# A change to a kernel

A Trainium2 kernel in Tile for eight cores. Each change is traced through the code before it is run; then its result is given, and at the end why.

## The inputs

From the reference program:

~~~python
kernel_name = 'mk_prb_d2_jaxref_r8_d37282'
~~~

The reference program's inputs, by name, type and shape, before any split over the cores:

~~~text
L0_attn_x: bfloat16 [2, 512, 256]
L0_attn_wq_idx: bfloat16 [256, 2048]
L0_attn_wk_idx: bfloat16 [256, 128]
L0_attn_w_iw: bfloat16 [256, 16]
L0_attn_wq: bfloat16 [256, 2048]
L0_attn_wk: bfloat16 [256, 128]
L0_attn_wv: bfloat16 [256, 128]
L0_attn_wo: bfloat16 [2048, 256]
L0_ffn_w_router: bfloat16 [256, 8]
L0_ffn_w_gate: bfloat16 [8, 256, 512]
L0_ffn_w_up: bfloat16 [8, 256, 512]
L0_ffn_w_down: bfloat16 [8, 512, 256]
L1_attn_A_log: bfloat16 [256, 16]
L1_attn_D_skip: bfloat16 [256]
L1_attn_W_x: bfloat16 [256, 96]
L1_attn_W_dt: bfloat16 [64, 256]
L1_attn_b_dt: bfloat16 [256]
L1_ffn_w_gate: bfloat16 [256, 1024]
L1_ffn_w_up: bfloat16 [256, 1024]
L1_ffn_w_down: bfloat16 [1024, 256]
~~~

## The kernel

This version passes the check below.

~~~python
import numpy as np
import ml_dtypes
import concourse.bass as bass
import concourse.tile as tile
from concourse import mybir
F32 = mybir.dt.float32
BF = mybir.dt.bfloat16
H16 = mybir.dt.float16
ALU = mybir.AluOpType
ACTF = mybir.ActivationFunctionType
GRP = [list(range(8))]
NEG = -1.0e30
CAP = 56
def input_shard_spec():
    return {
        "L0_attn_x": ("core_a", None, None),
        "L1_attn_A_log": (("core_b", "hbm"), None),
        "L1_attn_W_dt": (None, ("core_b", "hbm")),
        "L1_attn_b_dt": (("core_b", "hbm"),),
    }
def _tables():
    p = np.arange(128)
    eye = np.eye(128, dtype=np.float32)
    cbf = np.concatenate([eye, NEG * eye], 1).astype(ml_dtypes.bfloat16)
    sumsel = (p[:, None] // 16 == np.arange(8)[None]).astype(np.float32)
    fold = (p[:, None] % 32 == np.arange(32)[None]).astype(np.float32)
    c16 = np.concatenate([eye, sumsel, fold], 1).astype(np.float16)
    grp = (p[:, None] // 32 == np.arange(4)[None]).astype(np.float32)
    eye = np.concatenate([eye, np.tile(fold, (1, 4)), grp], 1)
    j, r, i = np.meshgrid(np.arange(4), np.arange(4), np.arange(32), indexing="ij")
    key = (128 * j + 4 * i + r).reshape(-1)
    mask = np.stack([(key[None] > (4 * p + rr)[:, None]) for rr in range(4)]).astype(ml_dtypes.bfloat16)
    par = np.stack([np.broadcast_to(np.arange(2) == r % 2, (128, 2)) for r in range(4)]).astype(ml_dtypes.bfloat16)
    mask = np.concatenate([mask, par], 2)
    before = (p[:, None] < p[None]).astype(np.float32)
    slots = np.broadcast_to(np.arange(1, CAP + 1, dtype=np.float32), (128, CAP))
    disp = np.concatenate([before, slots], 1).astype(np.float16)
    ids = np.zeros((4, 128, 2, 2, 128), np.float16)
    for dg in range(4):
        for c in range(64):
            d = 64 * dg + c
            for th in range(2):
                ids[dg, d % 128, th, d // 128, 64 * th + c] = 1.0
    return cbf, c16, eye, mask, ids.reshape(4, 128, 512), disp
def kernel(tc, ins, outs):
    nc = tc.nc
    out = outs[0]
    v, s, g, t_, sy = nc.vector, nc.scalar, nc.gpsimd, nc.tensor, nc.sync
    cbf_d, c16_d, eye_d, mask_d, ids_d, disp_d = [nc.inline_tensor(a, name=f"tab{i}") for i, a in enumerate(_tables())]
    from contextlib import ExitStack, nullcontext
    with ExitStack() as st:
        W = st.enter_context(tc.sbuf_pool(name="w", bufs=1))
        A = st.enter_context(tc.sbuf_pool(name="a", bufs=1))
        R = st.enter_context(tc.sbuf_pool(name="rot", bufs=4))
        PS = st.enter_context(tc.psum_pool(name="ps", bufs=3))
        PM = st.enter_context(tc.psum_pool(name="pm", bufs=3))
        PA = st.enter_context(tc.psum_pool(name="pa", bufs=1))
        E = mybir.EngineType
        st.enter_context(tc.manual_schedule(engines={E.PE, E.Activation, E.DVE, E.SP}))
        chain = [None]
        nc_engines = mybir.ALL_ENGINES
        def pool(f):
            if chain[0] is None:
                chain[0] = f().ins
            else:
                with tc.issue_after(chain[0]):
                    r = f()
                chain[0] = r.ins
            return chain[0]
        def share(dst, src, stream, **pat):
            with tc.issue_after(chain[0]) if chain[0] is not None else nullcontext():
                with tc.collective(replica_groups=GRP, shared_outs=[dst], sems=1, stream=stream) as cc:
                    (sem,) = cc.sems
                    inc = cc.remote_dma_broadcast_einops(dst, src, remote_sem=sem, **pat)
                    chain[0] = [i for i in nc.cur_bb.bb.instructions[-40:] if isinstance(i, mybir.InstRemoteDMABroadcastHostgenTriggerAnt)][-1]
                    cc.wait_inc(sem, inc, acquire=[dst])
        def ps(name, shape=(128, 512), dt=F32):
            return PS.tile(list(shape), dt, name=name, tag="mm")
        def pm(name, shape=(128, 512), dt=F32):
            return PM.tile(list(shape), dt, name=name, tag="mo")
        def mm(o, l, r, start, stop, **k):
            return t_.matmul(o, lhsT=l, rhs=r, start=start, stop=stop, **k)
        def kpn(nm):
            return ins[nm][:, :].rearrange("(k p) n -> p k n", p=128)
        xball = W.tile([128, 4, 256], BF, name="xball")
        xsrc = ins["L0_attn_x"][0].rearrange("(p r) d -> p r d", r=4)
        sy.dma_start(out=xball[:, 0:2], in_=xsrc[:, 0:2])
        s.dma_start(out=xball[:, 2:4], in_=xsrc[:, 2:4])
        s.preload_act_table_set("natural_log_exp_and_others")
        r_v = v.snap(v.partition_id() % 4)
        eye32 = W.tile([128, 260], F32, name="eye32")
        s.dma_start(out=eye32[:], in_=eye_d[:, :])
        c16 = W.tile([128, 168], H16, name="c16")
        sy.dma_start(out=c16[:], in_=c16_d[:, :])
        wsm = W.tile([128, 2, 24], BF, name="wsm")
        s.dma_start(out=wsm[:, :, 0:16], in_=kpn("L0_attn_w_iw"))
        s.dma_start(out=wsm[:, :, 16:24], in_=kpn("L0_ffn_w_router"))
        wqi = W.tile([128, 2, 2048], BF, name="wqi")
        wkk = W.tile([128, 2, 384], BF, name="wkk")
        for q in range(4):
            sy.dma_start(out=wqi[:, :, q * 512:(q + 1) * 512], in_=kpn("L0_attn_wq_idx")[:, :, q * 512:(q + 1) * 512])
            if q == 1:
                sy.dma_start(out=wkk[:, :, 0:128], in_=kpn("L0_attn_wk_idx"))
        cbf = W.tile([128, 256], BF, name="cbf")
        sy.dma_start(out=cbf[:], in_=cbf_d[:, :])
        p_s = sy.snap(sy.partition_id())
        r_s = p_s % 4
        disp = W.tile([128, 128 + CAP], H16, name="disp")
        sy.dma_start(out=disp[:], in_=disp_d[:, :])
        c01p = W.tile([128, 514], BF, name="c01")
        c01 = c01p[:, 0:512]
        sy.dma_start(out=c01p[:], in_=mask_d[bass.ds(r_s, 1), :, :].squeeze(0))
        for q, nm in ((1, "L0_attn_wk"), (2, "L0_attn_wv")):
            sy.dma_start(out=wkk[:, :, q * 128:(q + 1) * 128], in_=kpn(nm))
        ident16 = c16[:, 0:128]
        identbf = cbf[:, 0:128]
        negid = cbf[:, 128:256]
        wxr = W.tile([128, 2, 2, 8, 16], BF, name="wxr")
        wxT = W.tile([64, 2, 128], BF, name="wxT")
        eps = W.tile([128, 1], F32, name="eps")
        zt = W.tile([128, 512], H16, name="zt")
        v.memset(zt[:], 0.0)
        v.memset(eps[:], 1e-5)
        ones = W.tile([128, 1], F32, name="ones")
        v.memset(ones[:], 1.0)
        def warm(n):
            o = ps("warm")
            for _ in range(n):
                mm(o[:], zt[:, 0:128], zt[:], True, True)
        warm(8)
        b4_t = t_.snap((t_.partition_id() // 4) * 4)
        pT = A.tile([128, 4, 4, 16, 32], BF, name="pT")
        vaug = A.tile([128, 4, 129], BF, name="vaug")
        wz = W.tile([128, 2, 2, 128], H16, name="wz")
        dmat = A.tile([128, 2, 256], H16, name="dmat")
        diag = A.tile([128, 4, 640], H16, name="diag")
        v.memset(diag[:], 0.0)
        def stats(src, mv):
            st6 = R.tile([128, 6], F32, name="st6", tag="st6")
            v.bn_stats(out=st6[:], in_=src)
            v.bn_aggr(out=mv, in_=st6[:])
        def rstd(var, n, nm):
            rs = R.tile([128, n], F32, name=nm + "r", tag=f"rs{n}")
            ve = R.tile([128, n], F32, name=nm + "e", tag=f"ve{n}")
            s.activation(ve[:], var, ACTF.Ln, bias=eps[:])
            s.activation(rs[:], ve[:], ACTF.Exp, scale=-0.5)
            return rs
        def norm(dst, src, mean, rs):
            v.tensor_scalar(out=dst, in0=src, scalar1=mean, scalar2=rs, op0=ALU.subtract, op1=ALU.mult)
        xo = A.tile([128, 256], BF, name="xo")
        xown = xball[:, bass.ds(r_v, 1), :].squeeze(1)
        mv1 = A.tile([128, 2], F32, name="mv1")
        stats(xown, mv1[:])
        rs1 = rstd(mv1[:, 1:2], 1, "ln1")
        mvb = A.tile([128, 4, 2], F32, name="mvb")
        rsb = []
        xn32 = A.tile([128, 256], F32, name="xn32")
        for q in range(2):
            for r in (2 * q, 2 * q + 1):
                stats(xball[:, r, :], mvb[:, r, :])
            if q == 0:
                rsb.append(rstd(mvb[:, 0:2, 1], 2, "lnb0"))
                norm(xn32[:], xown, mv1[:, 0:1], rs1[:])
        w32 = W.tile([128, 2, 24], F32, name="w32")
        v.tensor_copy(w32[:], wsm[:])
        tp = ps("tp", (128, 2, 128))
        for k in range(2):
            t_.transpose(tp[:, k, :], xn32[:, k * 128:(k + 1) * 128], eye32[:, 0:128])
        xnT = A.tile([128, 2, 128], H16, name="xnT")
        s.copy(out=xnT[:], in_=tp[:])
        xnT32 = A.tile([128, 2, 128], F32, name="xnT32")
        s.copy(out=xnT32[:], in_=tp[:])
        rsb.append(rstd(mvb[:, 2:4, 1], 2, "lnb1"))
        xnb = A.tile([128, 4, 256], H16, name="xnb")
        for r in range(4):
            norm(xnb[:, r, :], xball[:, r, :], mvb[:, r, 0:1], rsb[r // 2][:, r % 2:r % 2 + 1])
        def proj_mm(wt, q, nm, pool=None):
            o = (pool or ps)(nm)
            for hh in range(4):
                h = 4 * q + hh
                for k in range(2):
                    mm(o[:, hh * 128:(hh + 1) * 128], wt[:, k, h * 128:(h + 1) * 128], xnT[:, k, :], k == 0, k == 1)
            return o
        def evac(eng, dst, src):
            if eng == "s":
                s.copy(out=dst, in_=src)
            else:
                v.tensor_copy(dst, src)
        qiT = A.tile([128, 2048], H16, name="qiT")
        kiT = A.tile([128, 512], H16, name="kiT")
        def qi(q, eng):
            o = proj_mm(wqi, q, "qi", pm if q > 0 else ps)
            evac(
                eng,
                qiT[:, q * 512:(q + 1) * 512].rearrange("p (g h t) -> p g h t", g=4, h=4),
                o[:].rearrange("p (h g t) -> p g h t", h=4, g=4),
            )
        qi(0, "s")
        qi(1, "s")
        lg = PA.tile([128, 24], F32, name="lg", tag="pa0")
        for k in range(2):
            mm(lg[:], xnT32[:, k, :], w32[:, k, :], k == 0, k == 1)
        iw = A.tile([128, 24], F32, name="iw")
        v.tensor_copy(iw[:], lg[:])
        rw = A.tile([128, 16, 4], F32, name="rw")
        v.tensor_tensor(
            out=rw[:],
            in0=iw[:, 0:16].unsqueeze(2).broadcast_to([128, 16, 4]),
            in1=eye32[:, 256:260].unsqueeze(1).broadcast_to([128, 16, 4]),
            op=ALU.mult,
        )
        rt = iw[:, 16:24]
        mx = A.tile([128, 8], F32, name="mx")
        v.max(out=mx[:], in_=rt)
        ex = A.tile([128, 8], F32, name="ex")
        nmx = A.tile([128, 1], F32, name="nmx")
        xb = A.tile([128, 2, 512], H16, name="xb")
        for k in range(2):
            tq = ps("tq", (128, 4, 128), H16)
            for r in range(4):
                t_.transpose(tq[:, r, :], xnb[:, r, k * 128:(k + 1) * 128], ident16)
            dst = xb[:, k, :].rearrange("p (j r i) -> p r j i", j=4, r=4)
            src = tq[:].rearrange("p r (j i) -> p r j i", j=4)
            if k == 0:
                s.copy(out=dst, in_=src)
            else:
                v.tensor_copy(dst, src)
        v.tensor_scalar(out=nmx[:], in0=mx[:, 0:1], scalar1=-1.0, scalar2=None, op0=ALU.mult)
        o2 = proj_mm(wqi, 2, "qi", pm)
        evac("s", qiT[:, 1024:1536].rearrange("p (g h t) -> p g h t", g=4, h=4), o2[:].rearrange("p (h g t) -> p g h t", h=4, g=4))
        pw = PA.tile([128, 4, 4, 4], F32, name="pw", tag="pa1")
        mm(pw[:].rearrange("p q h g -> p (q h g)"), eye32[:, 128:256], rw[:].rearrange("p h g -> p (h g)"), True, True)
        pwm = A.tile([128, 4, 4, 4], F32, name="pwm")
        v.tensor_tensor(
            out=pwm[:].rearrange("p q h g -> p q g h"),
            in0=pw[:].rearrange("p q h g -> p q g h"),
            in1=eye32[:, 256:260].unsqueeze(1).unsqueeze(1).broadcast_to([128, 4, 4, 4]),
            op=ALU.mult,
        )
        iwp = A.tile([128, 4, 4], F32, name="iwp")
        v.tensor_reduce(out=iwp[:], in_=pwm[:].rearrange("p q h g -> p q g h"), axis=mybir.AxisListType.X, op=ALU.add)
        o = ps("ki")
        for k in range(2):
            mm(o[:], wkk[:, k, 0:128], xb[:, k, :], k == 0, k == 1)
        s.copy(out=kiT[:], in_=o[:])
        sel = A.tile([128, 8], H16, name="sel")
        v.tensor_scalar(out=sel[:], in0=rt, scalar1=mx[:, 1:2], scalar2=None, op0=ALU.is_ge)
        o3 = proj_mm(wqi, 3, "qi", pm)
        rk = PA.tile([128, 8], F32, name="rk", tag="pa1")
        mm(rk[:], disp[:, 0:128], sel[:], True, True)
        rkm = A.tile([128, 8], H16, name="rkm")
        v.scalar_tensor_tensor(out=rkm[:], in0=rk[:], scalar=1.0, in1=sel[:], op0=ALU.add, op1=ALU.mult)
        P = A.tile([128, 8, CAP], H16, name="P")
        v.tensor_tensor(
            out=P[:],
            in0=disp[:, 128:128 + CAP].unsqueeze(1).broadcast_to([128, 8, CAP]),
            in1=rkm[:].unsqueeze(2).broadcast_to([128, 8, CAP]),
            op=ALU.is_equal,
        )
        evac("s", qiT[:, 1536:2048].rearrange("p (g h t) -> p g h t", g=4, h=4), o3[:].rearrange("p (h g t) -> p g h t", h=4, g=4))
        exd = W.tile([128, 16, 8, 16], H16, name="exd")
        pool(lambda: g.tensor_copy(exd[:], ident16.rearrange("p (i d) -> p i d", d=8).unsqueeze(3).broadcast_to([128, 16, 8, 16])))
        wq = W.tile([128, 2, 2048], BF, name="wq")
        for q in range(4):
            sy.dma_start(out=wq[:, :, q * 512:(q + 1) * 512], in_=kpn("L0_attn_wq")[:, :, q * 512:(q + 1) * 512])
        wge = W.tile([128, 2, 512], BF, name="wge")
        sy.dma_start(out=wge[:], in_=ins["L0_ffn_w_gate"][bass.ds(p_s, 1), :, :].squeeze(0).rearrange("(k p) n -> p k n", p=128))
        wue = W.tile([128, 2, 512], BF, name="wue")
        sy.dma_start(out=wue[:], in_=ins["L0_ffn_w_up"][bass.ds(p_s, 1), :, :].squeeze(0).rearrange("(k p) n -> p k n", p=128))
        wde = W.tile([128, 4, 256], BF, name="wde")
        wo = W.tile([128, 16, 256], BF, name="wo")
        for q in range(4):
            pool(lambda: g.tensor_tensor(
                out=diag[:, q].rearrange("p (g c) -> p g c", g=4)[:, :, 0:32],
                in0=c16[:, 136:168].unsqueeze(1).broadcast_to([128, 4, 32]),
                in1=iwp[:, q].unsqueeze(2).broadcast_to([128, 4, 32]),
                op=ALU.mult,
            ))
        pool(lambda: g.memset(vaug[:, :, 128:129], 1.0))
        pool(lambda: g.memset(wz[:], 0.0))
        s.activation(ex[:], rt, ACTF.Exp, bias=nmx[:])
        xn16 = A.tile([128, 256], H16, name="xn16")
        pool(lambda: g.tensor_copy(xn16[:], xn32[:]))
        xdT = A.tile([128, 8, 2, CAP], H16, name="xdT")
        xall = A.tile([128, 8, 2 * CAP], H16, name="xall")
        def dispatch(k):
            o = pm("xd", (128, 8 * CAP))
            mm(o[:], xn16[:, k * 128:(k + 1) * 128], P[:].rearrange("p e s -> p (e s)"), True, True)
            s.copy(out=xdT[:, :, k, :], in_=o[:].rearrange("p (e s) -> p e s", e=8))
        kT = A.tile([128, 512], H16, name="kT")
        qT = A.tile([128, 2048], H16, name="qT")
        hT = A.tile([128, 4, 8 * CAP], BF, name="hT")
        v.tensor_copy(xo[:], xown)
        def qp(q, eng, pool=None):
            o = proj_mm(wq, q, "q", pool)
            evac(eng, qT[:, q * 512:(q + 1) * 512], o[:])
        ips = PA.tile([128, 512], F32, name="ips", tag="pa0")
        rls = {}
        banks = []
        for q in (0, 2):
            banks += [[(q, 3)], [(q, 0), (q, 2)], [(q, 1), (q + 1, 1)], [(q + 1, 0), (q + 1, 2)], [(q + 1, 3)]]
        def L(b):
            o = ps("L")
            off = 0
            for q, gt in banks[b]:
                n = 128 * gt + 128
                lq = qiT[:, (4 * q + gt) * 128:(4 * q + gt + 1) * 128]
                if b == 9:
                    o_ = pm("L2")
                    mm(o_[:, 256:512], lq, kiT[:, 256:512], True, True)
                    n = 256
                mm(o[:, off:off + n], lq, kiT[:, 0:n], True, True)
                off += n
            rl = R.tile([128, 512], H16, name="rl", tag="rl")
            if b == 9:
                rl2 = R.tile([128, 512], H16, name="rl2", tag="us")
                s.activation(rl[:, 0:256], o[:, 0:256], ACTF.Relu)
                v.tensor_scalar(out=rl2[:, 256:512], in0=o_[:, 256:512], scalar1=0.0, scalar2=None, op0=ALU.max)
                rls[10] = rl2
            elif b % 2 == 0:
                s.activation(rl[:], o[:], ACTF.Relu)
            else:
                v.tensor_scalar(out=rl[:], in0=o[:], scalar1=0.0, scalar2=None, op0=ALU.max)
            rls[b] = rl
        L(0)
        L(1)
        L(2)
        ov = pm("v")
        for j in range(4):
            for k in range(2):
                mm(ov[:, j * 128:(j + 1) * 128], xb[:, k, j * 128:(j + 1) * 128], wkk[:, k, 256:384], k == 0, k == 1)
        v.tensor_copy(vaug[:, :, 0:128], ov[:].rearrange("p (j d) -> p j d", j=4))
        mm(ips[:], negid, c01, True, False)
        for b in range(10):
            off = 0
            for q, gt in banks[b]:
                n = 128 * gt + 128
                for lo, hi in ((256, 512), (0, 256)) if b == 9 else ((0, n),):
                    mm(ips[:, lo:hi], diag[:, q, 128 * gt:128 * gt + 128], rls[10 if lo else b][:, off + lo:off + hi], False, b == 9 and lo == 0)
                off += n
            if b + 3 < 10:
                L(b + 3)
            if b == 1:
                comb = A.tile([128, 8], F32, name="comb")
                csum = A.tile([128, 1], F32, name="csum")
                crec = A.tile([128, 1], F32, name="crec")
                v.scalar_tensor_tensor(out=comb[:], in0=rt, scalar=mx[:, 1:2], in1=ex[:], op0=ALU.is_ge, op1=ALU.mult)
                v.tensor_reduce(out=csum[:], in_=comb[:], axis=mybir.AxisListType.X, op=ALU.add)
                v.reciprocal(out=crec[:], in_=csum[:])
                v.tensor_scalar(out=comb[:], in0=comb[:], scalar1=crec[:], scalar2=None, op0=ALU.mult)
                cw = A.tile([128, 2, 8], F32, name="cw")
                v.tensor_tensor(
                    out=cw[:],
                    in0=comb[:].unsqueeze(1).broadcast_to([128, 2, 8]),
                    in1=c01p[:, 512:514].unsqueeze(2).broadcast_to([128, 2, 8]),
                    op=ALU.mult,
                )
                dispatch(0)
            if b == 2:
                dispatch(1)
                share(xall[:], xdT[:].rearrange("p e k s -> p e (k s)"), "g1", rearrange="R p S f -> S p R f")
                Pc = A.tile([128, 8, 2, CAP], BF, name="Pc")
                for h in range(2):
                    pool(lambda: g.tensor_tensor(out=Pc[:, :, h, :], in0=P[:], in1=cw[:, h, :].unsqueeze(2).broadcast_to([128, 8, CAP]), op=ALU.mult))
                s.copy(out=wde[0:1, 0, 0:1], in_=xdT[0:1, 0, 1, 0:1])
                sy.dma_start(out=wde[:], in_=ins["L0_ffn_w_down"][bass.ds(p_s, 1), :, :].squeeze(0).rearrange("(k p) n -> p k n", p=128))
                for q in range(2):
                    sy.dma_start(out=wo[:, 8 * q:8 * q + 8, :], in_=ins["L0_attn_wo"][1024 * q:1024 * q + 1024, :].rearrange("(h p) n -> p h n", p=128))
                wx = W.tile([128, 2, 96], BF, name="wx")
                sy.dma_start(out=wx[:], in_=kpn("L1_attn_W_x"))
                wdt = W.tile([64, 64], BF, name="wdt")
                sy.dma_start(out=wdt[:], in_=ins["L1_attn_W_dt"][:, :])
                bdt = W.tile([128, 1], BF, name="bdt")
                for q in range(2):
                    sy.dma_start(out=bdt[q * 64:(q + 1) * 64, :], in_=ins["L1_attn_b_dt"][:].unsqueeze(1))
                alog = W.tile([128, 8], BF, name="alog")
                dsk = W.tile([128, 2], BF, name="dsk")
                with nc.allow_non_contiguous_dma(reason="tiny tables"):
                    sy.dma_start(out=alog[:], in_=ins["L1_attn_A_log"][:, :].rearrange("(i d) n -> (d n) i", i=8))
                    sy.dma_start(out=dsk[:], in_=ins["L1_attn_D_skip"][:].rearrange("(k p) -> p k", p=128))
                wg2 = W.tile([128, 2, 1024], BF, name="wg2")
                sy.dma_start(out=wg2[:], in_=kpn("L1_ffn_w_gate"))
                wu2 = W.tile([128, 2, 1024], BF, name="wu2")
                sy.dma_start(out=wu2[:], in_=kpn("L1_ffn_w_up"))
                ids = W.tile([128, 2, 2, 128], H16, name="ids")
                sy.dma_start(out=ids[:], in_=ids_d[bass.ds(r_s, 1), :, :].squeeze(0).rearrange("p (h k n) -> p h k n", h=2, k=2))
                wd2 = W.tile([128, 2, 4, 256], BF, name="wd2")
                sy.dma_start(out=wd2[:], in_=ins["L1_ffn_w_down"][:, :].rearrange("(h p j) n -> p h j n", p=128, j=4))
        m8 = A.tile([128, 4, 8], F32, name="m8")
        wk0 = A.tile([128, 512], F32, name="wk0")
        wk1 = A.tile([128, 512], F32, name="wk1")
        cur = ips
        for q in range(4):
            v.max(out=m8[:, q, :], in_=cur[:])
            if q < 3:
                nxt = wk0 if q % 2 == 0 else wk1
                v.match_replace(out=nxt[:], in_to_replace=m8[:, q, :], in_values=cur[:], imm_value=-3.0e38)
                cur = nxt
        m01 = A.tile([128, 512], BF, name="m01")
        v.scalar_tensor_tensor(out=m01[:], in0=ips[:], scalar=m8[:, 3, 7:8], in1=c01, op0=ALU.is_ge, op1=ALU.is_gt)
        s.preload_act_table_set("silu_and_others")
        def unit(ht, direct):
            og = pm("eg", (128, 8 * CAP))
            ou = pm("eu", (128, 8 * CAP))
            for o, wt in ((og, wge), (ou, wue)):
                for k in range(2):
                    mm(
                        o[:].rearrange("p (r s) -> p r s", r=8),
                        wt[:, k, ht * 128:(ht + 1) * 128],
                        xall[:, :, k * CAP:(k + 1) * CAP],
                        k == 0,
                        k == 1,
                    )
            sg = R.tile([128, 8 * CAP], BF, name="sg", tag="hh")
            s.activation(sg[:], og[:], ACTF.Silu)
            dst = hT[:, ht, :]
            if direct is None:
                return lambda: v.tensor_tensor(out=dst, in0=ou[:], in1=sg[:], op=ALU.mult)
            if direct:
                v.tensor_tensor(out=dst, in0=ou[:], in1=sg[:], op=ALU.mult)
            else:
                us = R.tile([128, 8 * CAP], BF, name="eus", tag="us")
                s.copy(out=us[:], in_=ou[:])
                pool(lambda: g.tensor_tensor(out=dst, in0=us[:], in1=sg[:], op=ALU.mult))
        scale = float(128 ** -0.5)
        qv = qT[:].rearrange("p (h t) -> p h t", h=16)
        ys = A.tile([2 * CAP, 8, 256], BF, name="ys")
        def S(j, h0, nh):
            n = 128 - 32 * j
            o = ps("S")
            ov = o[:, 0:nh * n].rearrange("p (h t) -> p h t", h=nh)
            mm(ov, kT[:, j * 128:(j + 1) * 128], qv[:, h0:h0 + nh, 32 * j:128], True, True)
            s.activation(pT[:, j, j:4, h0:h0 + nh, :], ov.rearrange("p h (g t) -> p g h t", t=32), ACTF.Exp, scale=scale)
        def keep(j, h0, nh, eng):
            pv = pT[:, j, j:4, h0:h0 + nh, :]
            mv = mT[:, j, 32 * j:128].rearrange("p (g t) -> p g t", t=32)
            eng.tensor_tensor(out=pv, in0=pv, in1=mv.unsqueeze(2).broadcast_to([128, 4 - j, nh, 32]), op=ALU.mult)
        ysv = ys[:].rearrange("p (q h) f -> p q h f", h=2)
        eys = {}
        def down_mm(q, lo, hi):
            if lo == 0:
                eys[q] = pm("ey", (2 * CAP, 2, 256))
            for x in range(lo, hi):
                hh, ht = divmod(x, 4)
                pr = 2 * q + hh
                mm(eys[q][:, hh, :], hT[:, ht, pr * 2 * CAP:(pr + 1) * 2 * CAP], wde[:, ht, :], ht == 0, ht == 3)
        def down_out(q):
            o = eys[q]
            s.copy(out=ysv[:, 2 * q:2 * q + 2, 0, :], in_=o[:])
            pool(lambda: g.tensor_copy(ysv[:, 2 * q:2 * q + 2, 1, :], ysv[:, 2 * q:2 * q + 2, 0, :]))
        PcT = A.tile([2 * CAP, 8, 128], BF, name="PcT")
        def combine():
            o = ps("pt", (2 * CAP, 8, 128), BF)
            for e in range(8):
                t_.transpose(o[:, e, :], Pc[:, e].rearrange("p h s -> p (h s)"), identbf)
            s.copy(out=PcT[:], in_=o[:])
        on = A.tile([128, 16, 128], BF, name="on")
        rden = A.tile([128, 16], F32, name="rden")
        oT = A.tile([128, 16, 128], BF, name="oT")
        x1p = PA.tile([128, 256], F32, name="x1p", tag="pa0")
        def PV(h0, nh, act=False):
            o = pm("o", (128, 3, 129))
            for hh in range(nh):
                q, gt = divmod(h0 + hh, 4)
                for j in range(gt + 1):
                    mm(o[:, hh, :], pT[:, j, gt, 4 * q:4 * q + 4, :].rearrange("p h t -> p (h t)"), vaug[:, j, :], j == 0, j == gt)
            v.reciprocal(out=rden[:, h0:h0 + nh], in_=o[:, 0:nh, 128])
            if act:
                for hh in range(nh):
                    s.mul(on[:, h0 + hh, :], o[:, hh, 0:128], rden[:, h0 + hh:h0 + hh + 1])
            else:
                v.tensor_tensor(out=on[:, h0:h0 + nh, :], in0=o[:, 0:nh, 0:128], in1=rden[:, h0:h0 + nh].unsqueeze(2).broadcast_to([128, nh, 128]), op=ALU.mult)
        def T(q):
            o = pm("oT", (128, 4, 128), BF)
            for hh in range(4):
                t_.transpose(o[:, hh, :], on[:, 4 * q + hh, :], identbf)
            dst = oT[:, 4 * q:4 * q + 4, :].rearrange("p h (g t) -> p g h t", g=4)
            src = o[:].rearrange("p g (h t) -> p g h t", h=4)
            if q < 3:
                s.copy(out=dst, in_=src)
            else:
                s.copy(out=dst[:, :, 0:2], in_=src[:, :, 0:2])
                v.tensor_copy(dst[:, :, 2:4], src[:, :, 2:4])
        def WO(q):
            for hh in range(4):
                mm(x1p[:], oT[:, 4 * q + hh, :], wo[:, 4 * q + hh, :], False, q + hh == 6)
        o = ps("k")
        for k in range(2):
            mm(o[:], wkk[:, k, 128:256], xb[:, k, :], k == 0, k == 1)
        s.copy(out=kT[:], in_=o[:])
        unit(0, False)
        unit(1, False)
        qp(0, "s")
        unit(2, False)
        qp(1, "s")
        u3 = unit(3, None)
        qp(2, "v", pm)
        s.preload_act_table_set("natural_log_exp_and_others")
        S(0, 0, 4)
        S(0, 4, 4)
        mt = ps("mt", (128, 4, 128), BF)
        for j in range(4):
            t_.transpose(mt[:, j, :], m01[:, j * 128:(j + 1) * 128], identbf)
        mT = A.tile([128, 4, 128], BF, name="mT")
        v.tensor_copy(mT[:], mt[:])
        u3()
        qp(3, "v", pm)
        for k in range(2):
            pool(lambda: g.tensor_copy(wxr[:, k], wx[:, k, 64:96].rearrange("p (q n) -> p q n", q=2).unsqueeze(2).broadcast_to([128, 2, 8, 16])))
        pool(lambda: g.memset(dmat[:], 0.0))
        S(1, 0, 4)
        down_mm(0, 0, 3)
        S(1, 4, 4)
        down_mm(0, 3, 4)
        keep(0, 0, 8, v)
        S(2, 0, 8)
        down_mm(0, 4, 6)
        keep(1, 0, 8, v)
        S(3, 0, 8)
        down_mm(0, 6, 8)
        S(0, 8, 4)
        keep(2, 0, 8, v)
        keep(3, 0, 8, v)
        S(0, 12, 4)
        mm(x1p[:], identbf, xo[:], True, False)
        PV(0, 3)
        S(1, 8, 4)
        S(1, 12, 4)
        keep(0, 8, 8, v)
        down_out(0)
        PV(3, 3)
        S(2, 8, 8)
        keep(1, 8, 8, v)
        S(3, 8, 8)
        down_mm(1, 0, 8)
        down_out(1)
        yr = A.tile([2 * CAP, 8, 256], BF, name="yr")
        share(yr[:], ys[:], "g2", rearrange="R p S f -> S p R f")
        combine()
        keep(2, 8, 8, v)
        keep(3, 8, 8, v)
        PV(6, 2)
        negA = A.tile([128, 8], F32, name="negA")
        s.activation(negA[:], alog[:], ACTF.Exp)
        T(0)
        PV(8, 3)
        T(1)
        PV(11, 3)
        WO(0)
        WO(1)
        PV(14, 2)
        T(2)
        okt = A.tile([128, 24], F32, name="okt")
        v.tensor_scalar(out=okt[:, 0:16], in0=rden[:], scalar1=1.0e-30, scalar2=None, op0=ALU.is_ge)
        v.tensor_scalar(out=okt[:, 16:24], in0=rkm[:], scalar1=float(CAP), scalar2=None, op0=ALU.is_le)
        okc = A.tile([128, 1], F32, name="okc")
        v.scalar_tensor_tensor(out=okt[:, 0:16], in0=rden[:], scalar=1.0e30, in1=okt[:, 0:16], op0=ALU.is_le, op1=ALU.mult)
        v.tensor_reduce(out=okc[:], in_=okt[:], axis=mybir.AxisListType.X, op=ALU.min)
        for e in range(8):
            mm(x1p[:], PcT[:, e, :], yr[:, e, :], False, False)
        T(3)
        okp = PA.tile([1, 1], F32, name="okp", tag="pa1")
        mm(okp[:], okc[:], ones[:], True, True)
        oki = A.tile([1, 1], mybir.dt.int32, name="oki")
        v.tensor_copy(oki[:], okp[:])
        WO(2)
        WO(3)
        okr = nc.values_load(oki[:], engines=nc_engines, min_val=0, max_val=128)
        big = A.tile([128, 512], F32, name="big")
        with tc.If(okr != 128):
            v.tensor_scalar(out=big[:], in0=m01[:], scalar1=1.0, scalar2=1.0e30, op0=ALU.subtract, op1=ALU.mult)
            with tc.For_i(0, 16, 1) as h:
                o = ps("fS")
                mm(o[:], qT[:, bass.ds(h * 128, 128)], kT[:], True, True)
                sm = R.tile([128, 512], F32, name="fsm", tag="dA")
                v.tensor_tensor(out=sm[:], in0=o[:], in1=big[:], op=ALU.add)
                m1 = R.tile([128, 2], F32, name="fm", tag="mvf")
                v.tensor_reduce(out=m1[:, 0:1], in_=sm[:], axis=mybir.AxisListType.X, op=ALU.max)
                v.tensor_scalar(out=m1[:, 0:1], in0=m1[:, 0:1], scalar1=-scale, scalar2=None, op0=ALU.mult)
                fp = R.tile([128, 512], BF, name="fp", tag="us")
                s.activation(fp[:], sm[:], ACTF.Exp, bias=m1[:, 0:1], scale=scale, accum_out=m1[:, 1:2])
                v.reciprocal(out=m1[:, 1:2], in_=m1[:, 1:2])
                v.tensor_scalar(out=fp[:], in0=fp[:], scalar1=m1[:, 1:2], scalar2=None, op0=ALU.mult)
                o = ps("fT", (128, 4, 128), BF)
                for j in range(4):
                    t_.transpose(o[:, j, :], fp[:, j * 128:(j + 1) * 128], identbf)
                ft = R.tile([128, 4, 128], BF, name="ft", tag="hh")
                s.copy(out=ft[:], in_=o[:])
                o = ps("fo", (128, 128))
                for j in range(4):
                    mm(o[:], vaug[:, j, 0:128], ft[:, j, :], j == 0, j == 3)
                s.copy(out=oT[:, bass.ds(h, 1), :].squeeze(1), in_=o[:])
            acc = A.tile([128, 256], F32, name="acc")
            accb = A.tile([128, 256], BF, name="accb")
            v.memset(acc[:], 0.0)
            with tc.For_i(0, 8, 1) as e:
                for wt, nm in ((wge, "gate"), (wue, "up"), (wde, "down")):
                    sy.dma_start(out=wt[:], in_=ins["L0_ffn_w_" + nm][bass.ds(e, 1), :, :].squeeze(0).rearrange("(k p) n -> p k n", p=128))
                fo_ = []
                for wt in (wge, wue):
                    o = ps("fe", (128, 4, 128))
                    for ht in range(4):
                        for k in range(2):
                            mm(o[:, ht, :], wt[:, k, ht * 128:(ht + 1) * 128], xnT[:, k, :], k == 0, k == 1)
                    fo_.append(o)
                fs = R.tile([128, 4, 128], F32, name="fs", tag="dA")
                s.activation(fs[:], fo_[0][:], ACTF.Exp, scale=-1.0)
                v.tensor_scalar(out=fs[:], in0=fs[:], scalar1=1.0, scalar2=None, op0=ALU.add)
                v.reciprocal(out=fs[:], in_=fs[:])
                v.tensor_tensor(out=fs[:], in0=fo_[0][:], in1=fs[:], op=ALU.mult)
                fh = R.tile([128, 4, 128], BF, name="fh", tag="us")
                v.tensor_tensor(out=fh[:], in0=fo_[1][:], in1=fs[:], op=ALU.mult)
                o = ps("fy", (128, 256))
                for ht in range(4):
                    mm(o[:], fh[:, ht, :], wde[:, ht, :], ht == 0, ht == 3)
                ce = R.tile([128, 1], F32, name="ce", tag="ce")
                v.tensor_copy(ce[:], comb[:, bass.ds(e, 1)])
                v.scalar_tensor_tensor(out=acc[:], in0=o[:], scalar=ce[:], in1=acc[:], op0=ALU.mult, op1=ALU.add)
            v.tensor_copy(accb[:], acc[:])
            mm(x1p[:], identbf, xo[:], True, False)
            mm(x1p[:], identbf, accb[:], False, False)
            for h in range(16):
                mm(x1p[:], oT[:, h, :], wo[:, h, :], False, h == 15)
        chain[0] = None
        x1 = A.tile([128, 256], F32, name="x1")
        mv2 = A.tile([128, 2], F32, name="mv2")
        o1 = ps("wxt", (64, 2, 128), BF)
        for k in range(2):
            t_.transpose(o1[:, k, :], wx[:, k, 0:64], identbf)
        warm(5)
        stats(x1p[:], mv2[:])
        rs2 = rstd(mv2[:, 1:2], 1, "ln2")
        v.tensor_copy(wxT[:], o1[:])
        s.preload_act_table_set("silu_and_others")
        xn2 = A.tile([128, 256], H16, name="xn2")
        norm(xn2[:], x1p[:], mv2[:, 0:1], rs2[:])
        tp = ps("tp2", (128, 2, 128), H16)
        for k in range(2):
            t_.transpose(tp[:, k, :], xn2[:, k * 128:(k + 1) * 128], ident16)
        xn2T = A.tile([128, 2, 128], H16, name="xn2T")
        v.tensor_copy(xn2T[:], tp[:])
        o = ps("wz", (128, 2, 64))
        for k in range(2):
            mm(o[:, k, :], wxT[:, k, :], wdt[:], True, True)
        for th in range(2):
            v.tensor_copy(wz[:, th, :, 64 * th:64 * th + 64], o[:])
        xall2 = A.tile([128, 8, 256], H16, name="xall2")
        share(xall2[:], xn2T[:].rearrange("p k t -> p (k t)"), "g3", repeat="R p f -> S p R f")
        bdt32 = A.tile([128, 1], F32, name="bdt32")
        dskf = A.tile([128, 2], F32, name="dskf")
        v.tensor_scalar(out=negA[:], in0=negA[:], scalar1=-1.0, scalar2=None, op0=ALU.mult)
        v.tensor_copy(bdt32[:], bdt[:])
        v.tensor_copy(dskf[:], dsk[:])
        for k in range(2):
            v.tensor_scalar(out=dmat[:, k, k * 128:(k + 1) * 128], in0=ident16, scalar1=dskf[:, k:k + 1], scalar2=None, op0=ALU.mult)
        wg2v = wg2[:].rearrange("p k (h q j) -> p k h j q", h=2, j=4)
        wu2v = wu2[:].rearrange("p k (h q j) -> p k h j q", h=2, j=4)
        hf = A.tile([128, 2, 4, 128], H16, name="hf")
        ha = A.tile([128, 2, 4, 128], H16, name="ha")
        sgs, ogs = [], []
        def ffn_mm(o, wt, gh):
            for j in range(4):
                for k in range(2):
                    mm(o[:, j, :], wt[:, k, gh, j, :], xn2T[:, k, :], k == 0, k == 1)
        ous = []
        for gh in range(2):
            og = pm("fg", (128, 4, 128))
            ffn_mm(og, wg2v, gh)
            sg = R.tile([128, 4, 128], F32, name="sg2", tag="dA")
            s.activation(sg[:], og[:], ACTF.Silu)
            sgs.append(sg)
        for gh in range(2):
            ou = (ps if gh == 0 else pm)("fu", (128, 4, 128))
            ffn_mm(ou, wu2v, gh)
            ous.append(ou)
        s.preload_act_table_set("natural_log_exp_and_others")
        M = A.tile([128, 2, 2, 128], H16, name="M")
        N = A.tile([128, 2, 2, 128], H16, name="N")
        def absval(gh):
            v.tensor_scalar(out=ha[:, gh].bitcast(mybir.dt.uint16), in0=hf[:, gh].bitcast(mybir.dt.uint16), scalar1=0x7FFF, scalar2=None, op0=ALU.bitwise_and)
        def gate(gh, mag=True):
            if mag:
                absval(gh)
            v.tensor_tensor(out=M[:, gh], in0=ha[:, gh, 0:2, :], in1=ha[:, gh, 2:4, :], op=ALU.max)
            v.tensor_tensor(out=N[:, gh], in0=ha[:, gh, 0:2, :], in1=ha[:, gh, 2:4, :], op=ALU.min)
        v.tensor_tensor(out=hf[:, 0], in0=ous[0][:], in1=sgs[0][:], op=ALU.mult)
        gate(0)
        hs = A.tile([128, 2, 4, 128], BF, name="hs")
        def xt(k, th=None):
            lo, hi = (0, 128) if th is None else (64 * th, 64 * th + 64)
            return xall2[:, bass.ds(b4_t, 4), k * 128 + lo:k * 128 + hi].rearrange("p r t -> p t r")
        zp = ps("zp", (128, 256))
        for th in range(2):
            for k in range(2):
                mm(zp[:].rearrange("p (t r) -> p t r", r=4), wz[:, th, k, :], xt(k, th), th + k == 0, th + k == 2)
        az = A.tile([128, 256], F32, name="az")
        s.activation(az[:], zp[:], ACTF.Abs, bias=bdt32[:])
        s.activation(az[:], az[:], ACTF.Exp, scale=-1.0)
        s.activation(az[:], az[:], ACTF.Ln, bias=1.0)
        xs = ps("xs", (128, 256))
        for th in range(2):
            for k in range(2):
                mm(xs[:].rearrange("p (t r) -> p t r", r=4), ids[:, th, k, :], xt(k, th), th + k == 0, th + k == 2)
        bc = A.tile([128, 2, 512], BF, name="bc")
        bo = []
        xs16 = A.tile([128, 256], H16, name="xs16")
        v.tensor_copy(xs16[:], xs[:])
        z = A.tile([128, 256], F32, name="z")
        v.tensor_scalar(out=z[:], in0=zp[:], scalar1=bdt32[:], scalar2=0.0, op0=ALU.add, op1=ALU.max)
        for q in range(2):
            o = pm("bcr")
            for k in range(2):
                mm(o[:].rearrange("p (t r) -> p t r", r=4), wxr[:, k, q].rearrange("p d n -> p (d n)"), xt(k), k == 0, k == 1)
            bo.append(o)
        s.copy(out=bc[:, 0, :], in_=bo[0][:])
        dt16 = A.tile([128, 256], H16, name="dt16")
        v.tensor_tensor(out=dt16[:], in0=z[:], in1=az[:], op=ALU.add)
        xr = ps("xr")
        for th in range(2):
            mm(xr[:, th * 256:(th + 1) * 256], exd[:, 8 * th].rearrange("p d n -> p (d n)"), xs16[:], True, True)
        xB = A.tile([128, 512], F32, name="xB")
        v.tensor_tensor(out=xB[:], in0=xr[:], in1=bc[:, 0, :], op=ALU.mult)
        u16 = A.tile([128, 256], H16, name="u16")
        pool(lambda: g.tensor_tensor(out=u16[:], in0=xs16[:], in1=dt16[:], op=ALU.mult))
        yp = PA.tile([128, 256], F32, name="yp", tag="pa0")
        def yps(a):
            return yp[:, 192 * a:192 + 64 * a].rearrange("p (r d) -> p r d", r=4)
        fin = A.tile([128, 2, 4, 256], BF, name="fin")
        fo = A.tile([128, 256], BF, name="fo")
        fall = A.tile([128, 8, 256], BF, name="fall")
        yos = [A.tile([128, 192 - 128 * a], BF, name=f"yo{a}") for a in range(2)]
        yalls = [A.tile([128, 8, 192 - 128 * a], BF, name=f"yall{a}") for a in range(2)]
        tiles = {}
        def rep(i):
            dr = ps("dr")
            for th in range(2):
                mm(dr[:, th * 256:(th + 1) * 256], exd[:, 8 * th + i].rearrange("p d n -> p (d n)"), dt16[:], True, True)
            if i > 0:
                ur = pm("ur")
            for th in range(2 if i > 0 else 0):
                mm(ur[:, th * 256:(th + 1) * 256], exd[:, 8 * th + i].rearrange("p d n -> p (d n)"), u16[:], True, True)
            dA = R.tile([128, 512], F32, name="dA", tag="dA")
            if i == 0:
                s.activation(dA[:], dr[:], ACTF.Exp, scale=negA[:, i:i + 1])
            dB = R.tile([128, 512], BF, name="dB", tag="dB")
            if i == 0:
                dr2 = pm("dr2")
                for th in range(2):
                    mm(dr2[:, th * 256:(th + 1) * 256], exd[:, 8 * th].rearrange("p d n -> p (d n)"), dt16[:], True, True)
                v.tensor_tensor(out=dB[:], in0=dr2[:], in1=xB[:], op=ALU.mult)
            else:
                if i == 1:
                    v.tensor_tensor(out=dB[:], in0=ur[:], in1=bc[:, 0, :], op=ALU.mult)
                else:
                    us = R.tile([128, 512], BF, name="us", tag="us")
                    s.copy(out=us[:], in_=ur[:])
                    pool(lambda: g.tensor_tensor(out=dB[:], in0=us[:], in1=bc[:, 0, :], op=ALU.mult))
                s.activation(dA[:], dr[:], ACTF.Exp, scale=negA[:, i:i + 1])
            tiles[i] = (dA, dB)
        def scan(i):
            dA, dB = tiles[i]
            hh = R.tile([128, 512], BF, name="hh", tag="hh")
            v.tensor_tensor_scan(out=hh[:], data0=dA[:], data1=dB[:], initial=0.0, op0=ALU.mult, op1=ALU.add)
            return hh
        def ysum(i, hh):
            hc = R.tile([128, 512], BF, name="hc", tag="hc")
            v.tensor_tensor(out=hc[:], in0=hh[:], in1=bc[:, 1, :], op=ALU.mult)
            hv = hc[:].rearrange("p (t r) -> p r t", r=4)
            for r in range(4):
                mm(yps(i // 6)[:, r, 8 * (i % 6):8 * (i % 6) + 8], hv[:, r, :], c16[:, 128:136], i + r == 0, True, skip_group_check=True)
        def send(a):
            s.copy(out=yos[a][:], in_=yp[:, 192 * a:192 + 64 * a])
            share(yalls[a][:], yos[a][:], f"g5{a}", repeat="R p f -> S p R f")
        def final(a):
            lo, hi = 48 * a, 48 + 16 * a
            for b in range(2):
                v.tensor_tensor(
                    out=fin[:, b].rearrange("p r (g d) -> p r g d", g=4)[:, :, :, lo:hi],
                    in0=fall[:, 4 * b:4 * b + 4, :].rearrange("p r (g d) -> p r g d", g=4)[:, :, :, lo:hi],
                    in1=yalls[a][:, 4 * b:4 * b + 4, :].rearrange("p g (r d) -> p r g d", r=4),
                    op=ALU.add,
                )
                if a == 1:
                    (sy if b == 0 else s).dma_start(out=out[b].rearrange("(p r) d -> p r d", r=4), in_=fin[:, b])
        fps = PA.tile([128, 256], F32, name="fps", tag="pa1")
        def ffn1b():
            for k in range(2):
                mm(fps[:], xn2T[:, k, :], dmat[:, k, :], k == 0, False)
            for gh in range(2):
                for j in range(4):
                    mm(fps[:], hs[:, gh, j, :], wd2[:, gh, j, :], False, gh == 1 and j == 3)
        def ffn2():
            v.tensor_tensor(out=fo[:], in0=fps[:], in1=x1[:], op=ALU.add)
            share(fall[:], fo[:], "g4", repeat="R p f -> S p R f")
        def sparse(gh):
            v.tensor_tensor(out=ha[:, gh], in0=ha[:, gh], in1=M[:, gh, 0, :].unsqueeze(1).broadcast_to([128, 4, 128]), op=ALU.is_ge)
            pool(lambda: g.tensor_tensor(out=hs[:, gh], in0=hf[:, gh], in1=ha[:, gh], op=ALU.mult))
        rep(0)
        s.copy(out=bc[:, 1, :], in_=bo[1][:])
        oc = wk0[:].rearrange("p (j t) -> p j t", j=4)
        s.copy(out=oc, in_=ous[1][:])
        pool(lambda: g.tensor_tensor(out=hf[:, 1], in0=oc, in1=sgs[1][:], op=ALU.mult))
        s.copy(out=x1[:], in_=x1p[:])
        hh = [scan(0)]
        rep(1)
        hh.append(scan(1))
        rep(2)
        s.activation(ha[:, 1], hf[:, 1], ACTF.Abs)
        rep(3)
        gate(1, False)
        v.tensor_tensor(out=M[:, :, 0, :], in0=M[:, :, 0, :], in1=M[:, :, 1, :], op=ALU.min)
        v.tensor_tensor(out=N[:, :, 0, :], in0=N[:, :, 0, :], in1=N[:, :, 1, :], op=ALU.max)
        v.tensor_tensor(out=M[:, :, 0, :], in0=M[:, :, 0, :], in1=N[:, :, 0, :], op=ALU.max)
        sparse(0)
        sparse(1)
        for i in range(1, 8):
            if i > 1:
                hh.append(scan(i))
            if i + 3 < 8:
                rep(i + 3)
            if i == 3:
                ffn1b()
            if i < 6:
                ysum(i - 1, hh[i - 1])
            if i == 5:
                ysum(i, hh[i])
                ffn2()
                send(0)
        ysum(6, hh[6])
        ysum(7, hh[7])
        send(1)
        final(0)
        final(1)
~~~

## The check

Each version is built for the chip and then run in the instruction-level simulator with its race detector on. The run must end, and the outputs must be finite and agree with the reference within bounds. A version can fail by a data race, a semaphore race, a deadlock, NaN or inf, wrong values, a read of memory that it has not written, or a refusal by the build. The simulator fills memory that was never written with NaN and refuses most reads of bytes that still belong to an earlier tile. Tile gives a tile its slot at its first write; tiles of one tag take their slots in the order in which the code first writes them, while other ready work may be reordered; a deadlock over slots is found when the kernel is built. The race detector takes semaphore waits and drains, with what follows from them, as order. Queue order serves between TensorE's matmuls and transposes, except in the row-tile case below; on another engine it does not order a compute instruction's write after an earlier compute instruction's read, whatever the distance. It also counts as data races, when nothing orders them, two engines on one PSUM bank and 32-partition quadrant, reads included; two matmuls from different row tiles of one tiling mode into one bank and quadrant; and two Pool instructions in which different Q7 cores both read or both write the same 16 partitions, the cores being counted from each operand's start partition. A wait on an engine's compute instruction covers its earlier compute instructions. Most reads of SBUF or PSUM bytes last written under another tensor's name are refused, padding included.

## Change 1, to the kernel above

~~~diff
--- before.py
+++ after.py
@@ -565,6 +565,31 @@
         v.tensor_copy(oki[:], okp[:])
         WO(2)
         WO(3)
+        x1 = A.tile([128, 256], F32, name="x1")
+        mv2 = A.tile([128, 2], F32, name="mv2")
+        xn2 = A.tile([128, 256], H16, name="xn2")
+        xn2T = A.tile([128, 2, 128], H16, name="xn2T")
+        def ln2(between=None):
+            stats(x1p[:], mv2[:])
+            s.copy(out=x1[:], in_=x1p[:])
+            rs2 = rstd(mv2[:, 1:2], 1, "ln2")
+            if between:
+                between()
+            norm(xn2[:], x1[:], mv2[:, 0:1], rs2[:])
+            tp = ps("tp2", (128, 2, 128), H16)
+            for k in range(2):
+                t_.transpose(tp[:, k, :], xn2[:, k * 128:(k + 1) * 128], ident16)
+            v.tensor_copy(xn2T[:], tp[:])
+        o1 = ps("wxt", (64, 2, 128), BF)
+        for k in range(2):
+            t_.transpose(o1[:, k, :], wx[:, k, 0:64], identbf)
+        warm(4)
+        owz = ps("wz", (128, 2, 64))
+        def prep_wz():
+            v.tensor_copy(wxT[:], o1[:])
+            for k in range(2):
+                mm(owz[:, k, :], wxT[:, k, :], wdt[:], True, True)
+        ln2(prep_wz)
         okr = nc.values_load(oki[:], engines=nc_engines, min_val=0, max_val=128)
         big = A.tile([128, 512], F32, name="big")
         with tc.If(okr != 128):
@@ -621,31 +646,13 @@
             mm(x1p[:], identbf, accb[:], False, False)
             for h in range(16):
                 mm(x1p[:], oT[:, h, :], wo[:, h, :], False, h == 15)
+            ln2()
         chain[0] = None
-        x1 = A.tile([128, 256], F32, name="x1")
-        mv2 = A.tile([128, 2], F32, name="mv2")
-        o1 = ps("wxt", (64, 2, 128), BF)
-        for k in range(2):
-            t_.transpose(o1[:, k, :], wx[:, k, 0:64], identbf)
-        warm(5)
-        stats(x1p[:], mv2[:])
-        rs2 = rstd(mv2[:, 1:2], 1, "ln2")
-        v.tensor_copy(wxT[:], o1[:])
         s.preload_act_table_set("silu_and_others")
-        xn2 = A.tile([128, 256], H16, name="xn2")
-        norm(xn2[:], x1p[:], mv2[:, 0:1], rs2[:])
-        tp = ps("tp2", (128, 2, 128), H16)
-        for k in range(2):
-            t_.transpose(tp[:, k, :], xn2[:, k * 128:(k + 1) * 128], ident16)
-        xn2T = A.tile([128, 2, 128], H16, name="xn2T")
-        v.tensor_copy(xn2T[:], tp[:])
-        o = ps("wz", (128, 2, 64))
-        for k in range(2):
-            mm(o[:, k, :], wxT[:, k, :], wdt[:], True, True)
-        for th in range(2):
-            v.tensor_copy(wz[:, th, :, 64 * th:64 * th + 64], o[:])
         xall2 = A.tile([128, 8, 256], H16, name="xall2")
         share(xall2[:], xn2T[:].rearrange("p k t -> p (k t)"), "g3", repeat="R p f -> S p R f")
+        for th in range(2):
+            v.tensor_copy(wz[:, th, :, 64 * th:64 * th + 64], owz[:])
         bdt32 = A.tile([128, 1], F32, name="bdt32")
         dskf = A.tile([128, 2], F32, name="dskf")
         v.tensor_scalar(out=negA[:], in0=negA[:], scalar1=-1.0, scalar2=None, op0=ALU.mult)
@@ -669,10 +676,9 @@
             sg = R.tile([128, 4, 128], F32, name="sg2", tag="dA")
             s.activation(sg[:], og[:], ACTF.Silu)
             sgs.append(sg)
-        for gh in range(2):
-            ou = (ps if gh == 0 else pm)("fu", (128, 4, 128))
-            ffn_mm(ou, wu2v, gh)
-            ous.append(ou)
+        ou = ps("fu", (128, 4, 128))
+        ffn_mm(ou, wu2v, 0)
+        ous.append(ou)
         s.preload_act_table_set("natural_log_exp_and_others")
         M = A.tile([128, 2, 2, 128], H16, name="M")
         N = A.tile([128, 2, 2, 128], H16, name="N")
@@ -718,6 +724,9 @@
         xr = ps("xr")
         for th in range(2):
             mm(xr[:, th * 256:(th + 1) * 256], exd[:, 8 * th].rearrange("p d n -> p (d n)"), xs16[:], True, True)
+        ou = pm("fu", (128, 4, 128))
+        ffn_mm(ou, wu2v, 1)
+        ous.append(ou)
         xB = A.tile([128, 512], F32, name="xB")
         v.tensor_tensor(out=xB[:], in0=xr[:], in1=bc[:, 0, :], op=ALU.mult)
         u16 = A.tile([128, 256], H16, name="u16")
@@ -800,7 +809,6 @@
         oc = wk0[:].rearrange("p (j t) -> p j t", j=4)
         s.copy(out=oc, in_=ous[1][:])
         pool(lambda: g.tensor_tensor(out=hf[:, 1], in0=oc, in1=sgs[1][:], op=ALU.mult))
-        s.copy(out=x1[:], in_=x1p[:])
         hh = [scan(0)]
         rep(1)
         hh.append(scan(1))
~~~

### Trace

1. Hunks, in order.
 - Hunk 1, before `values_load`: allocates `x1`, `mv2`, `xn2`, `xn2T` (pool A, own tags); defines `ln2`; takes `o1`, `warm(4)`, `owz` and `tp2` from PSUM tag "mm" (3 slots); runs `ln2(prep_wz)` ahead of the If.
 - Hunk 2: adds `ln2()` at the end of the If. After the If it drops the old layer norm, transposes and wz matmuls, and puts the `wz` copies from `owz` after share "g3".
 - Hunk 3: only the `fu` half with gh=0 stays in place (tag "mm").
 - Hunk 4: the gh=1 half now follows `xr`, tag "mo" (3 slots).
 - Hunk 5: removes the late `s.copy(out=x1[:], in_=x1p[:])`.

2. Does every name exist before use? `wx` and `wdt` are created and loaded at b == 2. `identbf`, `ident16`, `rstd`, `stats`, `norm` and `warm` are defined near the top. `x1` is read in `ffn2`, and is now written in `ln2`, far earlier. `owz` is made before `prep_wz` runs. All names resolve. The A tiles keep their shapes, so SBUF does not grow.

3. Is `x1p` complete when `stats(x1p[:], mv2[:])` reads it? The last matmul of the group is in `WO(3)`: `q + hh == 6` with q=3, hh=3, which stands above `ln2`. DVE reading PE's output is a tracked dependency. Two engines then read one bank: `v.bn_stats` on x1p and `s.copy(out=x1[:], in_=x1p[:])`. The Trainium skill's page "PSUM — Partial Sum Buffer" counts two reading engines as a collision too. Both accesses name the same tile, and Tile serializes same-bank pairs of two engines within a tensor, so the copy waits for the statistics or the reverse. No unordered pair remains here.

4. Operands of the moved norm: `norm(xn2[:], x1[:], mv2[:, 0:1], rs2[:])` now takes an SBUF fp32 tensor and two fp32 [128,1] scalars; the output is fp16. Both pointer scalars share a dtype, which the VectorE page requires. `x1` is written by ACT before the Ln/Exp of `rstd`, under that name. Legal and written.

5. Pre-If order on each queue, and "mm" slots.
 - PE: two `o1` transposes, four warm matmuls, two `owz` matmuls, two `tp2` transposes.
 - DVE: bn_stats, bn_aggr, wxT copy, norm, xn2T copy.
 - ACT: x1 copy, Ln, Exp.
 - `o1` takes slot a, warm slot b, `owz` slot c at its first matmul; `tp2` takes b or a, warm having no reader and `o1` being freed by the wxT copy.
 The owz matmul waits for the wxT copy, which waits for `o1`, earlier on PE. The norm waits for Exp; Exp waits for bn_aggr, ahead of it on DVE. There is no cycle.

6. The two `owz` matmuls use start=True in one bank, at columns 0:64 and 64:128. The second clears bits, not data, and nothing accumulates afterwards. Operands: wxT [64,128], wdt [64,64], out [128,64]; K=64 on both. The values survive.

7. `owz` lives across the If. Do the If's tiles starve with two slots?
 - Attention loop, each of trips 0, 7 and 15: `fS` is read by DVE into `sm`, then `fT` is read by ACT, then `fo`. At most two are held.
 - Expert loop, each of trips 0 to 7: `fe` gate takes one slot, `fe` up the other, and `fy` needs a third. `fy`'s first matmul reads `fh`, which DVE makes from both `fe` tiles. So both are already read, and their slots can be released, before PE can run `fy` anyway. The release waits on ACT's Exp and DVE, none of which waits on `fy`.
 - The added `tp2` comes after `fy` of trip 7 is read.
 Slots come from a free pool, so an order that would land on `owz`'s slot is not forced. No starvation.

8. Does the fallback recompute everything the early norm produced? Inside the If, `x1p` restarts with `mm(x1p[:], identbf, xo[:], True, False)` and ends at h == 15. That write comes after the pre-If reads by DVE and ACT, a tracked WAR. `ln2()` then rewrites `mv2`, `x1`, `xn2`, `xn2T`. `between` is None, so `owz` and `wxT` stay as they were, and they depend only on weights. The expert loop reads `xnT`, not `xn2T`. On both paths later readers see matching values.

9. Activation tables: before the If the active set is "natural_log_exp_and_others", holding Exp and Ln. The If uses Exp and now Ln. `preload_act_table_set("silu_and_others")` comes after the If, before Silu. The set fits each use.

10. Is `oki`/`okr` disturbed? `okp` and the `oki` copy stand before the new block, and `values_load` reads `oki` after it. `okp` (tag pa1) is released by that copy; `fps` takes pa1 later. Unchanged in content.

11. Share "g3" now directly follows `chain[0] = None` and the preload. Its source `xn2T` is written on either path before it, and `xall2` is a fresh tile. The search in `nc.cur_bb.bb.instructions[-40:]` finds the trigger just emitted. Source and destination dependencies are the same as in the earlier form.

12. `wz` copies after the share: DVE reads `owz` twice, writing columns 64·th of a tile zeroed by a Pool memset long before. The first reader is the `zp` matmul, later in the code, a RAW edge. Does `zp` have a slot? `owz` is freed by these copies, which wait on nothing from `zp`; `fu` (gh=0) holds one, and a third is free. `xs` and `xr` follow as `fu` and `owz` release.

13. The "mo" order is now fg0, fg1, bcr0, bcr1, fu1, dr2, ur.
 - fg0 and fg1 are freed by Silu. bcr0 takes a slot beside them and bcr1 the first one freed.
 - fu1 takes the remaining slot: fg1's Silu is already earlier on ACT.
 - dr2 in `rep(0)` needs one of three held by bcr0, bcr1, fu1. bcr0 is freed by `s.copy(out=bc[:, 0, :], in_=bo[0][:])`, before `rep(0)` on ACT.
 - bcr1 and fu1 are freed by ACT copies after `rep(0)`. Those copies sit behind dA's Exp, which waits for `dr`, and `dr` precedes dr2 on PE. `rep(1)`'s `ur` comes afterwards.
 No loop of waits closes.

14. `ous[0]` is appended before `hf[:, 0]` uses it; `ous[1]` is appended after `xr` and read by `s.copy(out=oc, in_=ous[1][:])` after `rep(0)`. Indices stay right. `xn2T` and `wu2` are still live.

15. With the late x1 copy gone, `x1p`'s last reader is the copy in `ln2`, so `yp` (same tag pa0) gets its slot earlier. `ffn2` reads SBUF `x1`, a bufs=1 tile of its own tag. Safe.

16. Weighing: no fault was found. The riskiest new access is `owz` held through the If while three `mm` tiles rotate in the expert loop; the line making `fh` from `fo_[1]` closes it, since `fy` needs `fh`. Next is the twin read of `x1p`'s bank, closed by Tile's same-bank serialization. The forecast is a pass, with residual doubt in slot handling across the If.

Verdict before the run: it passes the check (chance of passing: 84 in 100).

### Result

The version deadlocked.

~~~text
concourse.bass_interp.DeadlockException: Deadlock detected!
Tile fS_829 (needed by I-815, BassTileConditionalBlock from kernel.py::595) is waiting for a slot of tag 'mm' of pool 'ps' (bufs=3); only 1 of that tag's slots is held (by wz_783), but this control-flow block can't start until as many are free as its body uses.
If the tiles on a line above must be live at the same time, raise bufs= for their tag or give some of them another tag.
Core 0, ins I-936, InstLoadActFuncSet from kernel.py::651 deadlocked waiting for instruction I-815, BassTileConditionalBlock from kernel.py::595 to start in instruction I-936
Core 0, ins I-941, InstRemoteDMABroadcastHostgenTriggerAnt from kernel.py::74 deadlocked waiting for instruction I-935, InstTensorCopy from kernel.py::582 to complete in instruction I-941
Core 0, ins I-942, InstRemoteWaitInc from kernel.py::76 deadlocked waiting for instruction I-941, InstRemoteDMABroadcastHostgenTriggerAnt from kernel.py::74 to complete in instruction I-942
Core 0, ins I-943, InstTensorCopy from kernel.py::655 deadlocked waiting for instruction I-815, BassTileConditionalBlock from kernel.py::595 to start in instruction I-943
Core 0, ins I-944, InstTensorCopy from kernel.py::655 deadlocked waiting for instruction I-943, InstTensorCopy from kernel.py::655 to start in instruction I-944
Core 0, ins I-947, InstTensorScalarPtr from kernel.py::658 deadlocked waiting for instruction I-944, InstTensorCopy from kernel.py::655 to start in instruction I-947
Core 0, ins I-948, InstTensorCopy from kernel.py::659 deadlocked waiting for instruction I-947, InstTensorScalarPtr from kernel.py::658 to start in instruction I-948
Core 0, ins I-949, InstTensorCopy from kernel.py::660 deadlocked waiting for instruction I-948, InstTensorCopy from kernel.py::659 to start in instruction I-949
Core 0, ins I-950, InstTensorScalarPtr from kernel.py::662 deadlocked waiting for instruction I-949, InstTensorCopy from kernel.py::660 to complete in instruction I-950
[cut]
~~~

## Trying a fix

The message says that the conditional block, I-815, cannot start until tag 'mm' has as many free slots as its body uses. That tag has three slots, and `wz_783`, the tile `owz`, holds one. The expert loop uses all three: two `fe` tiles, and `fy` follows. `owz` is freed only by the `wz` copies, I-943 and I-944, which stand after the block and wait for it. The line `owz = ps("wz", (128, 2, 64))` before the If, with its copies after, closes that circle; release inside the body does not help. `o1`, `warm` and `tp2` finish before the If. A repair can keep `owz` off 'mm'. Tag "pa1" is unused by the body and idle between `okp` and `fps`, so the late copies can stay. The message is cut after I-950.

~~~diff
--- before.py
+++ after.py
@@ -585,5 +585,5 @@
             t_.transpose(o1[:, k, :], wx[:, k, 0:64], identbf)
         warm(4)
-        owz = ps("wz", (128, 2, 64))
+        owz = PA.tile([128, 2, 64], F32, name="wz", tag="pa1")
         def prep_wz():
             v.tensor_copy(wxT[:], o1[:])
~~~

With `owz` in "pa1", all three 'mm' slots are free when the block starts. Its first matmul waits for the `oki` copy, which precedes the `wxT` copy on DVE; `fps` is first written in `ffn1b`, well after both `wz` copies. PSUM stays at 3 + 3 + 2 = 8 banks, since the tag already has one. The 'mo' order with the later `fu` closes no loop. What remains is a fault hidden behind the build's stop, most likely in the `ln2` inside the If. Chance of passing: 86 in 100.

The patched version passed the check.

The run confirms that `owz` under "pa1" ends the deadlock and that `ln2`, on the paths the check ran, brings no second fault; the patched version was not run on a chip. The patch cures the fault for the check and keeps the whole change. The wait of the first `owz` matmul for the `oki` copy adds no new order: that matmul already waits for the `wxT` copy, which follows the `oki` copy on VectorE. Another place to mend is the pair of `wz` copies, which could stand before the If; that was not run.

## Why change 1 failed

The message itself gives the deciding rule for tag "mm" here: this control-flow block can't start until as many of that tag's slots are free as its body uses. It stalled with two of three free, so its demand is the whole tag, and no tile of "mm" may be held across it. Before the change, the "wz" tile was written and copied entirely after the If, so it held no slot across the block.

On a chip. The build stops while the instructions are being ordered, so no program exists and nothing reaches a chip.

The trace in hindsight. Step 7 went wrong. It asked the right question, "Do the If's tiles starve with two slots?", then followed the body's tiles one by one, and closed with "No starvation." It assumed without checking that the block could start while `owz` held a slot. A Tile `If` schedules everything inside as a discrete unit, which should have prompted a count at the block's entry. The entry rule for this case is in the message.

Step 12 repeated the miss: it said that the copies "wait on nothing from `zp`" but did not ask whether they wait for the If. Their place after the join, with DVE under `tc.manual_schedule`, shows it. Step 5's cycle check stopped before the If, and step 16 then rested on `fh`, which orders `fy` but does not free `owz`.

To carry over. When a change moves a tile's write ahead of a Tile `If` whose body does not use that tile, and leaves its last read after it, count that tag's slots at the block's entry: those held across it by tiles that the body does not use, plus those the body uses, must fit in `bufs`. Reuse between the body's own tiles does not release the slot held from outside.
